# A change to a kernel

A Trainium2 kernel in raw Bass. Each change is traced through the code before it is run; then its result is given, and at the end why.

## The inputs

From the reference program:

~~~python
kernel_name = 'mk_seq_postln_d1_jaxref_r8_59e7ca'
~~~

The reference program's inputs, by name, type and shape:

~~~text
L0_attn_x: float32 [32, 256, 128]
L0_attn_W_in: float32 [512, 128]
L0_attn_conv_w: float32 [256, 1, 4]
L0_attn_conv_b: float32 [256]
L0_attn_W_x: float32 [33, 256]
L0_attn_A_log: float32 [256, 16]
L0_attn_D_param: float32 [256]
L0_attn_W_dt: float32 [256, 1]
L0_attn_b_dt: float32 [256]
L0_attn_W_out: float32 [128, 256]
L0_ffn_w1_w: float32 [512, 128]
L0_ffn_w1_s: float32 [512]
L0_ffn_w2_w: float32 [512, 128]
L0_ffn_w2_s: float32 [512]
L0_ffn_h1_w: float32 [512, 512]
L0_ffn_h1_s: float32 [512]
L0_ffn_h2_w: float32 [512, 512]
L0_ffn_h2_s: float32 [512]
L0_ffn_w3_w: float32 [128, 512]
L0_ffn_w3_s: float32 [128]
~~~

## The kernel

This version passes the check below. Parts that the changes do not touch are left out, as marked.

~~~python
from contextlib import ExitStack
import numpy as np
import concourse.bass as bass
from concourse import mybir
F32 = mybir.dt.float32
ALU = mybir.AluOpType
ACT = mybir.ActivationFunctionType
P = 128
SEQS, SEQ, DM = 32, 256, 128
DI, NS, TAPS = 256, 16, 4
NC = DI // P
HID = 512
NH = HID // P
TB = 512
NT = TB // P
PER = TB // SEQ
NB = SEQS * SEQ // TB
SN, SD = 8, 16
NG = NS // SN
GT = 4
GROUPS = NG * DI // SD // GT
TILES = GROUPS * GT
STEPS = TILES // 2
HALF = STEPS // NC
PARITIES = 2
LOADS = NC * PARITIES
# ... lines 27 to 29 left out
P_PAIRS = 4
# ... lines 31 to 35 left out
def decay_slot(b, u):
    return (TILES * b + u) % DA_RING
def taps_before(b):
    return 3 * b if b < 2 else 6 + (3 - POOL_TAPS) * (b - 2)
def states_of(k):
    return (0, 0, 1, 1, 1, 1, 0, 0)[k]
def build(nc, xT, win, wx, chp, alog, cwrow, sel, rep, wout, w1, w2, h1, h2, w3, scales, w3s, cent_in, ident_in, out):
    with ExitStack() as ctx:
# ... lines 44 to 47 left out
        def sem(name):
            return ctx.enter_context(nc.semaphore(name))
        win_sb = sb("win_sb", [P, 2 * DI])
        wx_sb = sb("wx_sb", [P, NC, 2 * NS + 1])
        wout_sb = sb("wout_sb", [P, NC, DM])
        w1_sb = sb("w1_sb", [P, HID])
        w2_sb = sb("w2_sb", [P, HID])
        h1_sb = sb("h1_sb", [P, NH, HID])
        h2_sb = sb("h2_sb", [P, NH, HID])
        w3_sb = sb("w3_sb", [P, NH, DM])
        chp_sb = sb("chp_sb", [P, NC, CHP])
        sc_sb = sb("sc_sb", [P, 1])
        negA = sb("negA", [P, TILES])
        sel_sb = sb("sel_sb", [P, PARITIES, 2 * SD])
        ident, cent = sb("ident", [P, P]), sb("cent", [P, P])
        mhalf, eps = sb("mhalf", [P, NT]), sb("eps", [P, NT])
        xT_sb = sb("xT_sb", [P, TB])
        xres = sb("xres", [P, TB])
        conv = sb("conv", [P, NC, TB])
        xs = sb("xs", [P, 2, NC, TB])
        zs = sb("zs", [P, 2, NC, TB])
        rows = sb("rows", [P, P])
        dts = sb("dts", [P, NC, TB])
        xds = sb("xds", [P, NC, TB])
        soft = xds
        brep = sb("brep", [P, NG, TB])
        crep = sb("crep", [P, 2, NG, TB])
        dtr = sb("dtr", [P, DT_SLOTS, GT, TB])
        xdr = sb("xdr", [P, XD_SLOTS, GT, TB])
# ... lines 77 to 82 stand in the diff
        diagD = x1[:].rearrange("p (a c) b -> p a c b", a=2)[:, 1, :, :]
        rep_sb = gT[:, 1, 0:PARITIES * P].rearrange("p (e m) -> p e m", e=PARITIES)
        x1T = sb("x1T", [P, 2, TB])
        hid = sb("hid", [P, NH, TB])
        g1 = sb("g1", [P, NH, TB])
        up = g1
        g2 = hid
        srow = g1
        xtap = hid[:, 1:TAPS, :]
        xtap0 = [hid[:, 0, :], gT[:, 1, :]]
        yo = sb("yo", [P, NT, DM])
        w3_raw = yo[:].rearrange("p a b -> p (a b)")
        wc1 = yo
        var1, ve1, rs1 = sb("var1", [P, NT]), sb("ve1", [P, NT]), sb("rs1", [P, NT])
        var2, ve2, rs2 = sb("var2", [P, NT]), sb("ve2", [P, NT]), sb("rs2", [P, NT])
        scr_rows = nc.dram_tensor("scr_rows", [2, 2 * NS, TB], F32, kind="Internal").ap()
        scr_dt = nc.dram_tensor("scr_dt", [2, NC, GT, PARITIES, SD, TB], F32, kind="Internal").ap()
        scr_xd = nc.dram_tensor("scr_xd", [2, NC, GT, PARITIES, SD, TB], F32, kind="Internal").ap()
        U = [ps(f"U{i}", [P, TB]) for i in range(2)]
        X = ps("X", [P, TB])
        GY = ps("GY", [P, 3 + NC, TB])
        G, Y = [GY[:, i, :] for i in range(3)], [GY[:, 3 + c, :] for c in range(NC)]
# ... lines 105 to 110 stand in the diff
                                                         sem("s_w3p"), sem("s_w3c"))
        s_pre0, s_soft0 = sem("s_pre0"), sem("s_soft0")
        s_dt0, s_xd0 = sem("s_dt0"), sem("s_xd0")
        s_xT, s_xT1, s_xres = sem("s_xT"), sem("s_xT1"), sem("s_xres")
        s_ip, s_conv0, s_tap, s_c1, s_xs = sem("s_ip"), sem("s_conv0"), sem("s_tap"), sem("s_c1"), sem("s_xs")
        s_xtap0, s_tap0 = sem("s_xtap0"), sem("s_tap0")
        s_conv1, s_xtap, s_tap1 = sem("s_conv1"), sem("s_xtap"), sem("s_tap1")
        s_z, s_zc, s_zs = sem("s_z"), sem("s_zc"), sem("s_zs")
        s_pr, s_rows, s_store = sem("s_pr"), sem("s_rows"), sem("s_store")
        s_b = [sem(f"s_b{g}") for g in range(NG)]
        s_c = [[sem(f"s_c{par}{g}") for g in range(NG)] for par in range(2)]
        s_dtb, s_pre, s_soft, s_dt, s_xd = sem("s_dtb"), sem("s_pre"), sem("s_soft"), sem("s_dt"), sem("s_xd")
        s_dts = [sem(f"s_dts{c}") for c in range(NC)]
        s_xds = [sem(f"s_xds{c}") for c in range(NC)]
        s_dtr = [[sem(f"s_dtr{i}{q}") for q in range(GT)] for i in range(DT_SLOTS)]
        s_xdr = [[sem(f"s_xdr{i}{q}") for q in range(GT)] for i in range(XD_SLOTS)]
        s_rdt, s_rxd = sem("s_rdt"), sem("s_rxd")
        s_X, s_start = sem("s_X"), sem("s_start")
        s_dA, s_u, s_h, s_p, s_y = sem("s_dA"), sem("s_u"), sem("s_h"), sem("s_p"), sem("s_y")
        s_gate, s_op = sem("s_gate"), sem("s_op")
        s_var1, s_rs1, s_x1, s_x1t, s_x1c = sem("s_var1"), sem("s_rs1"), sem("s_x1"), sem("s_x1t"), sem("s_x1c")
        s_ga, s_sg, s_up, s_upc, s_hid = sem("s_ga"), sem("s_sg"), sem("s_up"), sem("s_upc"), sem("s_hid")
        s_h1, s_g1, s_h2, s_g2, s_w3 = sem("s_h1"), sem("s_g1"), sem("s_h2"), sem("s_g2"), sem("s_w3")
        s_w3t, s_yoa = sem("s_w3t"), sem("s_yoa")
        s_var2, s_rs2, s_yo, s_out = sem("s_var2"), sem("s_rs2"), sem("s_yo"), sem("s_out")
        def halves(x):
            return x.rearrange("p (s t) -> p s t", s=PER)
        def flat(x):
            return x.rearrange("p a b -> p (a b)")
        def x_of(b):
            return x1T[:, 1, :] if b == 1 else xT_sb[:]
        def tile_of(x, t):
            return x[:, t * P:(t + 1) * P]
# ... lines 144 to 149 stand in the diff
        BGATE = (G2, G1, Y1, G2)
        BUP = (Y1, G2, G1, Y1)
        BH1 = (G0, G1, G2, Y0)
        BH2 = (G1, G2, G0, G1)
        BH1_2 = (GY[:, 0:2, :], GY[:, 2:4, :])
        BH2_2 = (GY[:, 1:3, :], GY[:, 0:2, :])
        BLAST = (U[0][:], U[1][:], X[:], Y0)
        def bank_in(b):
            return G0 if b < 2 else Y0
# ... lines 159 to 164 left out
        def load_of(b, k):
            c, i = divmod(k, GROUPS // NC)
# ... lines 167 to 169 left out
        def slot_of(b, k, slots):
            c, e, _ = load_of(b, k)
            return group_no(b, c, e) % slots
        def loads_up_to(b, k, slots):
            c, e, _ = load_of(b, k)
# ... lines 175 to 181 left out
        def _(sp):
            def load_xT(b):
                sp.dma_start(x_of(b), xT[:, bass.ts(b, TB)]).then_inc(s_xT1 if b == 1 else s_xT, 16)
            def store_rows(b, ts):
                for t in ts:
                    sp.dma_start(rows_of(b, t), rows[t * 2 * NS:(t + 1) * 2 * NS, :]).then_inc(s_store, 16)
            def spread_C(b, gs):
                for g in gs:
                    piece = scr_rows[b % 2, NS + g * SN:NS + (g + 1) * SN, :]
                    sp.dma_start(crep[:, b % 2, g, :], piece.unsqueeze(0).to_broadcast([SD, SN, TB])).then_inc(s_c[b % 2][g], 16)
            def spread_B(b, g):
# ... lines 193 to 195 left out
                sp.dma_start(brep[:, g, :], piece.unsqueeze(0).to_broadcast([SD, SN, TB])).then_inc(s_b[g], 16)
            def store_steps(b, c, scr, x, s_stored):
                sp.dma_start(scr[b % 2, c].rearrange("q e d t -> (q e d) t"), x[:, c, :]).then_inc(s_stored[c], 16)
            def spread_steps(b, c, e, scr, o, s_o):
                slot = group_no(b, c, e) % len(s_o)
                for q in range(GT):
# ... lines 202 to 210 stand in the diff
            load_xT(1)
            sp.dma_start(flat(srow[:, 0:3, :]), scales[:, 0:3 * HID].to_broadcast([P, 3 * HID])).then_inc(s_weights, 16)
            sp.dma_start(w1_sb[:], w1).then_inc(s_weights, 16)
            sp.dma_start(w2_sb[:], w2).then_inc(s_weights, 16)
            sp.dma_start(h1_sb[:], h1.rearrange("(c p) m -> p c m", p=P)).then_inc(s_weights, 16)
            sp.wait_ge(s_rows, 1)
            store_rows(0, range(0, NT, 2))
            sp.wait_ge(s_store, 16 * NT)
# ... lines 219 to 223 left out
            store_steps(0, 0, scr_xd, xds, s_xds)
# ... lines 225 to 232 left out
            store_steps(0, 1, scr_xd, xds, s_xds)
# ... lines 234 to 244 left out
            sp.dma_start(srow[:, 3, :], scales[:, 3 * HID:4 * HID].to_broadcast([P, HID])).then_inc(s_weights2, 16)
            sp.dma_start(h2_sb[:], h2.rearrange("(c p) m -> p c m", p=P)).then_inc(s_weights2, 16)
            def run(j, scan, intake, front, back, tail):
                I, A, F, T = j + 2, j + 1, j - 1, j - 2
                if scan:
                    if j > 0:
                        sp.wait_ge(s_dA, TILES * j)
                        spread_steps(j, 1, 1, scr_dt, dtr, s_dtr)
                        sp.wait_ge(s_u, TILES * j)
# ... lines 254 to 257 left out
                if intake:
                    sp.wait_ge(s_c1, A + 1)
                    sp.wait_ge(s_z, 2 * A + 2)
                    load_xT(I)
                if scan and j > 0:
                    sp.wait_ge(s_u, TILES * j + 3 * GT)
                    spread_steps(j, 1, 1, scr_xd, xdr, s_xdr)
                if front:
                    sp.wait_ge(s_rows, A + 1)
                    store_rows(A, range(NT))
# ... lines 268 to 270 left out
                    store_steps(A, 0, scr_xd, xds, s_xds)
                    sp.wait_ge(s_dts[0], 16 * (A + 1))
                    sp.wait_ge(s_dA, TILES * j + 4 * GT)
                    spread_steps(A, 0, 0, scr_dt, dtr, s_dtr)
                    sp.wait_ge(s_store, 16 * NT * (A + 1))
                    spread_B(A, 0)
                    sp.wait_ge(s_xds[0], 16 * (A + 1))
                    sp.wait_ge(s_u, TILES * j + 4 * GT)
# ... lines 279 to 284 left out
                    store_steps(A, 1, scr_xd, xds, s_xds)
                    sp.wait_ge(s_u, TILES * j + 7 * GT)
# ... lines 287 to 299 left out
                if front:
                    sp.wait_ge(s_dts[1], 16 * (A + 1))
                    sp.wait_ge(s_dA, TILES * j + 7 * GT)
# ... lines 303 to 307 left out
        def _(pool):
# ... lines 309 to 311 left out
            def times_dt(b, c):
                pool.wait_ge(s_dt, 2 * b + 1 + c)
                pool.wait_ge(s_xs, 2 * b + 1 + c)
                if b > 0:
                    pool.wait_ge(s_xds[c], 16 * b)
                nc.gpsimd.tensor_tensor(xds[:, c, :], dts[:, c, :], xs[:, b % 2, c, :], ALU.mult).then_inc(s_xd, 1)
            def output_term(b, v):
                g = states_of(v // 2)
                if v in (0, HALF // 2):
                    pool.wait_ge(s_c[b % 2][g], 16 * (b // 2 + 1))
                if v >= P_PAIRS or b > 0:
                    pool.wait_ge(s_y, GROUPS * b + (v - P_PAIRS) // 2 + 1)
                pool.wait_ge(s_h, TILES * b + 2 * v + 2)
                hs, qs = 2 * (v % H_PAIRS), 2 * (v % P_PAIRS)
                nc.gpsimd.tensor_tensor(pb[:, qs:qs + 2, :], hb[:, hs:hs + 2, :],
                                        crep[:, b % 2, g:g + 1, :].to_broadcast([P, 2, TB]), ALU.mult).then_inc(s_p, 1)
            def rsqrt(var, ve, rs, s_var, n_var, s_rs, n_rs, ts=slice(0, NT)):
# ... lines 329 to 332 left out
            def add_tap0(b, i):
                pool.wait_ge(s_conv0, b + 1)
                pool.wait_ge(s_xtap0, POOL_TAPS * (b - 2) + i + 1)
                if i > 0:
                    pool.wait_ge(s_tap0, POOL_TAPS * (b - 2) + i)
                s = TAPS - 1 - i
                acc = halves(conv[:, 0, :])[:, :, s:SEQ]
                nc.gpsimd.tensor_tensor(acc, acc, halves(xtap0[i])[:, :, 0:SEQ - s], ALU.add).then_inc(s_tap0, 1)
            def scale_plain(w, i):
                pool.wait_ge(s_weights, 16 * 4)
                nc.gpsimd.tensor_tensor(w[:], w[:], srow[:, i, :], ALU.mult).then_inc(s_wsc, 1)
            def scale_hidden(w, i, half):
                pool.wait_ge(*((s_weights, 16 * 4) if i < 3 else (s_weights2, 16 * 2)))
                o = w[:, 2 * half:2 * half + 2, :]
                nc.gpsimd.tensor_tensor(o, o, srow[:, i:i + 1, :].to_broadcast([P, 2, HID]), ALU.mult).then_inc(s_wsc, 1)
            def add_tap(b, s):
                pool.wait_ge(s_xtap, 4 * (b - 2) + s + 1)
                if s > 1:
                    pool.wait_ge(s_tap1, 3 * (b - 2) + s - 1)
                acc = halves(conv[:, 1, :])[:, :, s:SEQ]
                nc.gpsimd.tensor_tensor(acc, acc, halves(xtap[:, s - 1, :])[:, :, 0:SEQ - s], ALU.add).then_inc(s_tap1, 1)
            nc.gpsimd.memset(mhalf[:], -0.5).then_inc(s_zero, 1)
# ... lines 355 to 370 stand in the diff
                    if v == 3 and back:
                        rsqrt(var1, ve1, rs1, s_var1, F + 1, s_rs1, 2 * F + 2)
                    if v == 7 and j == NB + 1:
                        rsqrt(var2, ve2, rs2, s_var2, T + 1, s_rs2, 2 * T + 2, slice(0, 2))
                        rsqrt(var2, ve2, rs2, s_var2, T + 2, s_rs2, 2 * T + 4, slice(2, 4))
                    if v in (7, 8) and back:
                        for m in range(2 * (v - 7), 2 * (v - 7) + 2):
                            pool.wait_ge(s_sg, 4 * F + 1 + m)
                            pool.wait_ge(s_upc, 4 * F + 1 + m)
                            nc.gpsimd.tensor_tensor(hid[:, m, :], hid[:, m, :], up[:, m, :], ALU.mult).then_inc(s_hid, 1)
# ... lines 381 to 383 left out
                        add_dt(A, 0)
                        times_dt(A, 0)
                    if v == 11 and front:
                        add_dt(A, 1)
                    if v == 12 and front:
                        times_dt(A, 1)
# ... lines 390 to 404 stand in the diff
                        scale_hidden(h2_sb, 3, 1)
                    if scan:
                        output_term(j, v)
            rounds(run)
        @block.scalar
        def _(act):
            def decay(b, u):
                k, q = divmod(u, GT)
# ... lines 413 to 417 left out
                    act.wait_ge(s_dtr[slot][q], 16 * loads_up_to(b, k, DT_SLOTS))
                if u >= DA_RING or b > 0:
                    act.wait_ge(s_h, TILES * b + u - DA_RING + 1)
                nc.scalar.activation(halves(dA[:, decay_slot(b, u), :])[:, :, 1:SEQ], halves(BREP[q] if by_product(b, k) else dtr[:, slot, q, :])[:, :, 1:SEQ],
                                     ACT.Exp, scale=negA[:, u:u + 1]).then_inc(s_dA, 1)
            def fill_X(b, i):
# ... lines 424 to 431 stand in the diff
                nc.scalar.activation(conv[:, 0, :], bank_in(b), ACT.Identity, bias=chp_sb[:, 0, CB:CB + 1],
                                     scale=chp_sb[:, 0, CW + TAPS - 1:CW + TAPS]).then_inc(s_conv0, 1)
            def copy_conv(b):
                act.wait_ge(s_c1, b + 1)
                nc.scalar.activation(conv[:, 1, :], bank_c1(b), ACT.Identity, bias=chp_sb[:, 1, CB:CB + 1]).then_inc(s_conv1, 1)
            def tap_first(b):
# ... lines 438 to 440 left out
                for i in range(POOL_TAPS):
                    nc.scalar.activation(xtap0[i], bank_in(b), ACT.Copy, scale=chp_sb[:, 0, CW + i:CW + i + 1]).then_inc(s_xtap0, 1)
            def conv_second(b):
                act.wait_ge(s_c1, b + 1)
                nc.scalar.activation(conv[:, 1, :], bank_c1(b), ACT.Identity, bias=chp_sb[:, 1, CB:CB + 1],
                                     scale=chp_sb[:, 1, CW + TAPS - 1:CW + TAPS]).then_inc(s_xtap, 1)
                if b > 2:
                    act.wait_ge(s_h1, 4 * (b - 3) + 4)
                for s in range(1, TAPS):
                    k = TAPS - 1 - s
                    nc.scalar.activation(xtap[:, s - 1, :], bank_c1(b), ACT.Copy,
                                         scale=chp_sb[:, 1, CW + k:CW + k + 1]).then_inc(s_xtap, 1)
            def silu_conv(b, c):
                if c == 0:
                    act.wait_ge(s_tap, taps_before(b + 1))
                elif b < 2:
                    act.wait_ge(s_conv1, b + 1)
                else:
                    act.wait_ge(s_tap1, 3 * b - 3)
                nc.scalar.activation(xs[:, b % 2, c, :], conv[:, c, :], ACT.Silu).then_inc(s_xs, 1)
            def copy_z(b, c):
                act.wait_ge(s_z, 2 * b + 1 + c)
                nc.scalar.activation(zs[:, b % 2, c, :], BZ, ACT.Copy).then_inc(s_zc, 1)
            def silu_z(b):
                act.wait_ge(s_zc, 2 * b + 2)
                z = flat(zs[:, b % 2, :, :])
# ... lines 467 to 475 stand in the diff
                act.wait_ge(s_xds[c], 16 * b)
                act.wait_ge(s_xd, 2 * b - 1 + c)
                for f, o in ((ACT.Abs, soft), (ACT.Relu, dts)):
                    if between is not None and f == ACT.Relu:
                        between()
                    nc.scalar.activation(o[:, c, :], BDT, f, bias=chp_sb[:, c, BD:BD + 1],
# ... lines 482 to 487 left out
            def softplus_part(c, f):
                o = soft if f == ACT.Abs else dts
                nc.scalar.activation(o[:, c, :], BDT0, f, bias=chp_sb[:, c, BD:BD + 1],
                                     scale=chp_sb[:, c, WD:WD + 1]).then_inc(s_pre0, 1)
            def softplus_rest(c):
                act.wait_ge(s_pre0, 2 * c + 2)
                nc.scalar.activation(soft[:, c, :], soft[:, c, :], ACT.Exp, scale=-1.0).then_inc(s_soft0, 1)
                act.wait_ge(s_soft0, 2 * c + 1)
                nc.scalar.activation(soft[:, c, :], soft[:, c, :], ACT.Ln, bias=1.0).then_inc(s_soft0, 1)
            def start_sum(b, c):
                act.wait_ge(s_gate, 2 * b - 1 + c)
                act.wait_ge(s_xs, 2 * b + 1 + c)
# ... lines 500 to 503 left out
                nc.scalar.activation(Y[c], xs[:, b % 2, c, :], ACT.Copy, scale=chp_sb[:, c, DP:DP + 1]).then_inc(s_start, 1)
            def gelu(o, bank2, s_in, s_done, b, m, n):
                if o is g2 and b + 3 < NB:
# ... lines 507 to 511 left out
                    last = nc.scalar.activation(o[:, t, :], bank_of(t), ACT.Square, scale=DM ** -0.5,
                                                accum_out=var[:, t:t + 1])
                last.then_inc(s_done, 1)
            nc.scalar.dma_start(win_sb[:], win).then_inc(s_win, 16)
            nc.scalar.dma_start(chp_sb[:], chp).then_inc(s_chp, 16)
            nc.scalar.dma_start(negA[:], alog).then_inc(s_alog, 16)
# ... lines 518 to 544 stand in the diff
            fill_X(0, 0)
            for u in range(GT, AHEAD):
                decay(0, u)
            def run(j, scan, intake, front, back, tail):
                I, A, F, T = j + 2, j + 1, j - 1, j - 2
                for v in range(STEPS):
                    if v == 9 and scan and not front:
# ... lines 552 to 558 stand in the diff
                        copy_rows(A)
                        softplus_lines(A, 0)
                        softplus_logs(A, 0)
                    for u in (2 * v + AHEAD, 2 * v + AHEAD + 1):
                        if u < TILES and scan:
                            decay(j, u)
                        if u >= TILES and front:
                            decay(A, u - TILES)
                        if u == 32 and back and scan:
                            gelu(g1, flat(BH1_2[0]), s_h1, s_g1, F, 0, 2)
                            gelu(g1, flat(BH1_2[1]), s_h1, s_g1, F, 2, 2)
                        if u == 34 and front:
                            fill_X(A, 0)
                    if v == 11 and back and not scan:
                        for m in range(NH):
                            gelu(g1, BH1[m], s_h1, s_g1, F, m, 1)
                    if v == 3 and scan:
                        fill_X(j, 1)
                    if v == 3 and back:
                        act.wait_ge(s_op, F + 1)
                        variances(x1, lambda t: tile_of(BOUT, t), var1, range(NT), s_var1)
                    if v == 12 and j == 0:
                        act.wait_ge(s_raw, 16 * 3)
                        act.wait_ge(s_sc, 16)
                        nc.scalar.activation(w3_raw, w3_raw, ACT.Copy, scale=sc_sb[:]).then_inc(s_w3x, 1)
                    if v == 13 and j == 0:
                        act.wait_ge(s_wop, 1)
                        nc.scalar.activation(flat(wout_sb[:]), G0[:, 0:DI], ACT.Copy).then_inc(s_wo, 1)
                    if v == 14 and j == 0:
                        act.wait_ge(s_w3p, 1)
                        nc.scalar.activation(flat(w3_sb[:]), G0, ACT.Copy).then_inc(s_w3c, 1)
# ... lines 590 to 613 left out
                    if v == 5 and front and not back:
                        silu_conv(A, 0)
                        silu_conv(A, 1)
# ... lines 617 to 619 left out
                    if v == 5 and back:
                        act.wait_ge(s_x1t, F + 1)
                        nc.scalar.activation(x1T[:, F % 2, :], BX1, ACT.Copy).then_inc(s_x1c, 1)
                    if v == 6:
# ... lines 624 to 627 left out
                        if j == NB + 1:
                            act.wait_ge(s_out, 16 * T)
                            for t in range(NT):
# ... lines 631 to 636 left out
                            nc.scalar.activation(yo[:, 3, :], BLAST[3][:, 0:P], ACT.Copy, scale=rs2[:, 3:4]).then_inc(s_yoa, 1)
                        if front and back:
                            act.wait_ge(s_tap, taps_before(A + 1))
                            act.wait_ge(s_tap1, 3 * A - 3)
                            nc.scalar.activation(flat(xs[:, A % 2, :, :]), flat(conv[:]), ACT.Silu).then_inc(s_xs, 2)
                        for m in range(NH) if back else ():
# ... lines 643 to 645 left out
                            nc.scalar.activation(up[:, m, :], BUP[m], ACT.Copy).then_inc(s_upc, 1)
                            if m == 1 and tail:
# ... lines 648 to 650 left out
                                variances(yo, lambda t: tile_of(BW3, t), var2, range(NT), s_var2)
# ... lines 652 to 658 left out
                    if v == 15 and intake and not back:
                        conv_second(I)
            rounds(run)
        @block.vector
        def _(dve):
            def taps(b):
                moved = POOL_TAPS if b > 1 else 0
                for s in range(1, TAPS - moved):
                    k = TAPS - 1 - s
# ... lines 668 to 673 left out
                    nc.vector.scalar_tensor_tensor(out=acc, in0=halves(bank_in(b))[:, :, 0:SEQ - s],
                                                   scalar=chp_sb[:, 0, CW + k:CW + k + 1], in1=acc,
                                                   op0=ALU.mult, op1=ALU.add).then_inc(s_tap, 1)
            def gate(b, c):
                dve.wait_ge(s_y, GROUPS * b + GROUPS // NC * (c + 1))
                dve.wait_ge(s_zs, b + 1)
                if c == 1 and 2 <= b + 2 < NB:
                    dve.wait_ge(s_tap0, POOL_TAPS * (b + 1))
                if b > 0:
                    dve.wait_ge(s_op, b)
                nc.vector.tensor_tensor(gT[:, c, :], Y[c], zs[:, b % 2, c, :], ALU.mult).then_inc(s_gate, 1)
            def scaled(o, bank, rs, s_rs, n_rs):
# ... lines 686 to 691 stand in the diff
            taps(0)
# ... lines 693 to 698 stand in the diff
            dve.wait_ge(s_xs, 2)
            nc.vector.tensor_tensor(xds[:, 0, :], dts[:, 0, :], xs[:, 0, 0, :], ALU.mult).then_inc(s_xd, 1)
            def run(j, scan, intake, front, back, tail):
                I, A, F, T = j + 2, j + 1, j - 1, j - 2
                for v in range(STEPS):
                    if scan:
                        if v == 5 and back:
                            scaled(x1, BOUT, rs1, s_rs1, 2 * F + 2).then_inc(s_x1, 1)
                        k, q = divmod(2 * v, GT)
                        c, e, fresh = load_of(j, k)
                        slot = slot_of(j, k, XD_SLOTS)
                        if by_product(j, k):
                            dve.wait_ge(s_b[states_of(k)], 16)
                        elif v == 6 and j == 0:
# ... lines 713 to 724 stand in the diff
                                nc.vector.tensor_tensor(U[i][:], X[:], xdr[:, slot, q + i, :], ALU.mult).then_inc(s_u, 1)
                        if v == 9 and tail:
                            scaled(yo, BW3, rs2, s_rs2, 2 * T + 2).then_inc(s_yo, 1)
                        if v == 10:
                            gate(j, 0)
                        if v >= H_PAIRS or j > 0:
                            dve.wait_ge(s_p, STEPS * j + v - H_PAIRS + 1)
                        for i in range(2):
                            u = 2 * v + i
                            dve.wait_ge(s_dA, TILES * j + u + 1)
                            dve.wait_ge(s_u, TILES * j + u + 1)
                            nc.vector.tensor_tensor_scan(hb[:, 2 * (v % H_PAIRS) + i, :], dA[:, decay_slot(j, u), :], U[i][:],
                                                         0.0, ALU.mult, ALU.add).then_inc(s_h, 1)
# ... lines 738 to 743 left out
                    if v == 5 and j == NB + 1:
                        dve.wait_ge(s_rs2, 2 * T + 2)
                        for t in range(2):
                            last = nc.vector.tensor_scalar(yo[:, t, :], BLAST[t][:, 0:P], rs2[:, t:t + 1], None, ALU.mult)
                        last.then_inc(s_yo, 1)
                        dve.wait_ge(s_rs2, 2 * T + 4)
                        nc.vector.tensor_scalar(yo[:, 2, :], BLAST[2][:, 0:P], rs2[:, 2:3], None, ALU.mult).then_inc(s_yo, 1)
# ... lines 751 to 753 left out
                        scaled(yo, BW3, rs2, s_rs2, 2 * T + 2).then_inc(s_yo, 1)
            rounds(run)
        @block.tensor
        def _(pe):
            def in_proj(b):
                pe.wait_ge(s_xT1 if b == 1 else s_xT, 16 * max(b, 1) if b != 1 else 16)
# ... lines 760 to 765 stand in the diff
                last.then_inc(s_c1, 1)
            def in_proj1(b):
                pe.wait_ge(s_xT, 16 * b)
                nc.tensor.matmul(bank_c1(b), win_sb[:, P:DI], x_of(b), start=True, stop=True).then_inc(s_c1, 1)
# ... lines 770 to 782 stand in the diff
                for c in range(NC):
                    last = nc.tensor.matmul(BDT if b else BDT0, wx_sb[:, c, 2 * NS:2 * NS + 1].to_broadcast([P, P]),
                                            xs[:, b % 2, c, :], start=(c == 0), stop=(c == NC - 1))
                last.then_inc(s_dtb, 1)
            def start_sum(b, c):
                pe.wait_ge(s_xs, 2 * b + 1 + c)
                nc.tensor.matmul(Y[c], diagD[:, c, :], xs[:, b % 2, c, :], start=True, stop=False,
                                 skip_group_check=True).then_inc(s_start, 1)
            def sum_group(b, k):
                c, e, _ = load_of(b, k)
                if k % (GROUPS // NC) == 0:
                    pe.wait_ge(s_start, 2 * b + 1 + c)
                pe.wait_ge(s_p, STEPS * b + 2 * k + 2)
                for q in range(GT):
                    rows32 = slice(q * 2 * SD, (q + 1) * 2 * SD)
                    last = nc.tensor.matmul(GY[rows32, 3 + c, :], sel_sb[:, e, :], pb[:, (GT * k + q) % (2 * P_PAIRS), :],
                                            start=False, stop=(k % (GROUPS // NC) == GROUPS // NC - 1),
                                            skip_group_check=True, tile_position=(0, q * 2 * SD))
                last.then_inc(s_y, 1)
            def hidden(to, w, m, x, s_x, s_done, b):
                for k in range(NH):
                    if m == 0:
                        pe.wait_ge(s_x, 4 * b + 1 + k)
                    last = nc.tensor.matmul(to, w[:, k, m * P:(m + 1) * P], x[:, k, :], start=(k == 0), stop=(k == NH - 1))
                last.then_inc(s_done, 1)
            def gate_proj(b, m):
                nc.tensor.matmul(BGATE[m], w1_sb[:, m * P:(m + 1) * P], x1T[:, b % 2, :], start=True, stop=True).then_inc(s_ga, 1)
            def up_proj(b, m):
                nc.tensor.matmul(BUP[m], w2_sb[:, m * P:(m + 1) * P], x1T[:, b % 2, :], start=True, stop=True).then_inc(s_up, 1)
            def down_last(b):
                for t in range(NT):
                    nc.tensor.matmul(BLAST[t][:, 0:P], tile_of(x1T[:, b % 2, :], t), ident[:], is_transpose=True, start=True, stop=False,
                                     skip_group_check=True)
                pe.wait_ge(s_g2, 4 * b + 4)
                for t in range(NT):
                    for k in range(NH):
                        last = nc.tensor.matmul(BLAST[t][:, 0:P], tile_of(g2[:, k, :], t), w3_sb[:, k, :],
                                                start=False, stop=(k == NH - 1), skip_group_check=True)
                    last.then_inc(s_w3t, 1)
            def add_x1(b):
                pe.wait_ge(s_g2, 4 * b + 3)
                for t in range(NT):
                    nc.tensor.matmul(tile_of(BW3, t), tile_of(x1T[:, b % 2, :], t), ident[:], is_transpose=True, start=(t == 0), stop=False,
                                     skip_group_check=True)
            def down(b):
                pe.wait_ge(s_w3c, 1)
                pe.wait_ge(s_g2, 4 * b + 4)
                for k in range(NH):
                    for t in range(NT):
                        last = nc.tensor.matmul(tile_of(BW3, t), tile_of(g2[:, k, :], t), w3_sb[:, k, :],
                                                start=False, stop=(k == NH - 1), skip_group_check=True)
                last.then_inc(s_w3, 1)
            def out_proj(b):
                pe.wait_ge(s_wo, 1)
                pe.wait_ge(s_xres, 16 * b + 16)
                pe.wait_ge(s_gate, 2 * b + 2)
                for t in range(NT):
                    nc.tensor.matmul(tile_of(BOUT, t), tile_of(xres[:], t), cent[:], start=(t == 0), stop=False, skip_group_check=True)
                for t in range(NT):
                    for c in range(NC):
                        last = nc.tensor.matmul(tile_of(BOUT, t), tile_of(gT[:, c, :], t), wout_sb[:, c, :],
                                                start=False, stop=(c == NC - 1), skip_group_check=True)
                last.then_inc(s_op, 1)
            def turn_x1(b):
                pe.wait_ge(s_x1, b + 1)
# ... lines 848 to 864 stand in the diff
                replicate(0, q, dts, s_rdt)
# ... lines 866 to 871 stand in the diff
                    pe.wait_ge(s_u, GT * k + q + 1)
                    replicate(1 - k % PARITIES, q, dts, s_rdt)
            pe.wait_ge(s_ident, 16)
            pe.wait_ge(s_diag, NC)
            pe.wait_ge(s_sel, 16)
            def run(j, scan, intake, front, back, tail):
                I, A, F, T = j + 2, j + 1, j - 1, j - 2
                for v in range(STEPS):
# ... lines 880 to 883 left out
                    if v == 1 and j == 0:
                        pe.wait_ge(s_u, 3 * GT - 3)
                        in_proj(1)
                        pe.wait_ge(s_u, 3 * GT - 2)
                        in_conv(1)
                        pe.wait_ge(s_u, 3 * GT - 1)
# ... lines 890 to 893 left out
                    if v == 0 and tail and j != NB:
                        hidden(BH2[1], h2_sb, 1, g1, s_g1, s_h2, T)
                    if v == 1 and tail and j != NB:
                        if front:
                            pe.wait_ge(s_xtap, 4 * A - 4)
                        hidden(BH2[2], h2_sb, 2, g1, s_g1, s_h2, T)
# ... lines 900 to 912 left out
                    if v == 3 and tail:
                        pe.wait_ge(s_g2, 4 * T + 1)
                        hidden(BH2[3], h2_sb, 3, g1, s_g1, s_h2, T)
# ... lines 916 to 918 left out
                    if v == 4 and back:
                        turn_x1(F)
                    if v == 4 and tail:
                        if j == NB + 1:
                            down_last(T)
                        else:
# ... lines 925 to 930 stand in the diff
                            last = nc.tensor.matmul(tile_of(G0, c), wout_raw[:, c * P:(c + 1) * P], cent[:], start=(c == 0),
                                                    stop=True, skip_group_check=True)
                        last.then_inc(s_wop, 1)
                    if v == 13 and j == 0:
                        pe.wait_ge(s_w3x, 1)
                        pe.wait_ge(s_wo, 1)
                        for k in range(NH):
                            last = nc.tensor.matmul(tile_of(G0, k), w3_raw[:, k * P:(k + 1) * P], cent[:], start=(k == 0),
                                                    stop=True, skip_group_check=True)
                        last.then_inc(s_w3p, 1)
                    if v == 6 and back:
# ... lines 942 to 948 left out
                        if not tail:
                            pe.wait_ge(s_rows, j + 1)
# ... lines 951 to 973 left out
                    if v == 9 and back:
# ... lines 975 to 979 left out
                        hidden(BH1[0], h1_sb, 0, hid, s_hid, s_h1, F)
# ... lines 981 to 983 left out
                    if v == 10 and back:
                        if front:
                            pe.wait_ge(s_rows, A + 1)
                        hidden(BH1[1], h1_sb, 1, hid, s_hid, s_h1, F)
                    if v == 10 and back:
                        if front:
                            pe.wait_ge(s_pre, 4 * A)
                        hidden(BH1[2], h1_sb, 2, hid, s_hid, s_h1, F)
                    if v == (13 if back else 15) and intake:
                        if back:
                            pe.wait_ge(s_g1, 4 * F + 1)
# ... lines 995 to 1005 stand in the diff
                            pe.wait_ge(s_gate, 2 * j + 1)
                        hidden(BH1[3], h1_sb, 3, hid, s_hid, s_h1, F)
                    if v == 14 and back:
                        pe.wait_ge(s_g1, 4 * F + 2)
                        if j == 1:
                            pe.wait_ge(s_wsc, 6)
                        hidden(BH2[0], h2_sb, 0, g1, s_g1, s_h2, F)
                    if v == 15 and j == NB - 1:
                        hidden(BH2[1], h2_sb, 1, g1, s_g1, s_h2, F)
                        hidden(BH2[2], h2_sb, 2, g1, s_g1, s_h2, F)
            rounds(run)
def kernel(L0_attn_x, L0_attn_W_in, L0_attn_conv_w, L0_attn_conv_b, L0_attn_W_x, L0_attn_A_log, L0_attn_D_param,
# ... lines 1018 to 1023 left out
    def chan(a, k):
        return arr(a).reshape(NC, P, k).transpose(1, 0, 2)
    x = arr(L0_attn_x).reshape(SEQS * SEQ, DM)
    chp = np.concatenate([chan(L0_attn_conv_w, TAPS), chan(L0_attn_conv_b, 1), chan(L0_attn_D_param, 1),
                          chan(L0_attn_W_dt, 1), chan(L0_attn_b_dt, 1)], axis=2)
    by_tile = arr(L0_attn_A_log).reshape(NC, GT, PARITIES, SD, NG, SN)
    alog = np.stack([by_tile[k // (GROUPS // NC), q, k % PARITIES, :, states_of(k), :].reshape(P)
                     for k in range(GROUPS) for q in range(GT)], axis=1)
    sel = np.zeros((SD, SN, PARITIES, PARITIES, SD), dtype=np.float32)
# ... lines 1033 to 1035 left out
    rep = np.tile(sel.reshape(P, PARITIES, 2 * SD).transpose(2, 1, 0), (GT, 1, 1))
    cwrow = arr(L0_attn_conv_w).reshape(DI, TAPS)[P:].T.reshape(1, TAPS * P)
    scales = np.concatenate([arr(s).reshape(HID) for s in (L0_ffn_w1_s, L0_ffn_w2_s, L0_ffn_h1_s, L0_ffn_h2_s)])
    ins = {
        "xT": x.T, "win": arr(L0_attn_W_in).T, "wx": arr(L0_attn_W_x).T, "chp": chp, "alog": alog,
        "cwrow": cwrow, "sel": sel.reshape(P, PARITIES, 2 * SD), "rep": rep,
# ... lines 1042 to 1055 left out
~~~

## The check

Each version is built for the chip and then run in the instruction-level simulator with its race detector on. The run must end, and the outputs must be finite and agree with the reference within bounds. A version can fail by a data race, a semaphore race, a deadlock, NaN or inf, wrong values, a read of memory that it has not written, or a refusal by the build. The simulator fills memory that was never written with NaN and refuses most reads of bytes that still belong to an earlier tile.

## Change 1, to the kernel above

~~~diff
--- before.py
+++ after.py
@@ -77,6 +77,7 @@
         dA = sb("dA", [P, DA_RING, TB])
         hb = sb("hb", [P, 2 * H_PAIRS, TB])
         pb = sb("pb", [P, 2 * P_PAIRS, TB])
+        zeros = pb[:, 2 * P_PAIRS - 1, 0:2 * P]
         gT = sb("gT", [P, NC, TB])
         x1 = sb("x1", [P, NT, DM])
         wout_raw = x1[:].rearrange("p a b -> p (a b)")[:, 0:DI]
@@ -105,6 +106,7 @@
         s_win, s_chp, s_ident, s_wx, s_weights = (sem("s_win"), sem("s_chp"), sem("s_ident"), sem("s_wx"),
                                                   sem("s_weights"))
         s_alog, s_cw, s_wc1, s_sel, s_diag, s_rep = sem("s_alog"), sem("s_cw"), sem("s_wc1"), sem("s_sel"), sem("s_diag"), sem("s_rep")
+        s_warm = sem("s_warm")
         s_zero, s_aexp, s_aneg = sem("s_zero"), sem("s_aexp"), sem("s_aneg")
         s_wsc, s_weights2 = sem("s_wsc"), sem("s_weights2")
         s_sc, s_raw, s_w3x, s_wop, s_wo, s_w3p, s_w3c = (sem("s_sc"), sem("s_raw"), sem("s_w3x"), sem("s_wop"), sem("s_wo"),
@@ -144,6 +146,7 @@
         G0, G1, G2, Y0, Y1 = G + Y
         BROWS0, BDT0 = U[1][:], U[0][:]
         BREP = (G0, G1, G2, Y1)
+        BFIRST = (X[:], Y0)
         BROWS, BDT = G1, G2
         BZ = G2
         BOUT, BX1, BW3 = Y1, Y1, G0
@@ -202,9 +205,9 @@
                     piece = scr[b % 2, c, q, e]
                     sp.dma_start(o[:, slot, q, :], piece.unsqueeze(1).to_broadcast([SD, SN, TB])).then_inc(s_o[slot][q], 16)
             load_xT(0)
-            sp.dma_start(rep_sb, rep).then_inc(s_rep, 16)
             sp.dma_start(wc1[:], cwrow.to_broadcast([P, TAPS * P])).then_inc(s_cw, 16)
             sp.dma_start(wx_sb[:], wx.rearrange("(c p) m -> p c m", p=P)).then_inc(s_wx, 16)
+            sp.dma_start(rep_sb, rep).then_inc(s_rep, 16)
             sp.dma_start(ident[:], ident_in).then_inc(s_ident, 16)
             sp.dma_start(sel_sb[:], sel).then_inc(s_sel, 16)
             sp.dma_start(sc_sb[:], w3s).then_inc(s_sc, 16)
@@ -355,16 +358,16 @@
             nc.gpsimd.memset(eps[:], EPS).then_inc(s_zero, 1)
             pool.wait_ge(s_win, 16)
             pool.wait_ge(s_cw, 16)
-            nc.gpsimd.tensor_tensor(wc1[:], wc1[:], win_sb[:, P:DI].unsqueeze(1).to_broadcast([P, TAPS, P]), ALU.mult).then_inc(s_wc1, 1)
-            scale_plain(w1_sb, 0)
-            scale_plain(w2_sb, 1)
-            scale_hidden(h1_sb, 2, 0)
-            scale_hidden(h1_sb, 2, 1)
+            for k in (2, 0):
+                o = wc1[:, k:k + 2, :]
+                nc.gpsimd.tensor_tensor(o, o, win_sb[:, P:DI].unsqueeze(1).to_broadcast([P, 2, P]), ALU.mult).then_inc(s_wc1, 1)
             pool.wait_ge(s_soft0, 4)
             pool.wait_ge(s_dt, 1)
             nc.gpsimd.tensor_tensor(dts[:, 1, :], dts[:, 1, :], soft[:, 1, :], ALU.add).then_inc(s_dt, 1)
             pool.wait_ge(s_xd, 1)
             times_dt(0, 1)
+            scale_plain(w1_sb, 0)
+            scale_plain(w2_sb, 1)
             def run(j, scan, intake, front, back, tail):
                 I, A, F, T = j + 2, j + 1, j - 1, j - 2
                 for v in range(STEPS):
@@ -390,15 +393,17 @@
                     if v == 15 and intake and back:
                         for i in range(POOL_TAPS):
                             add_tap0(I, i)
-                    if v == 0 and j == 1:
+                    if v == 14 and j == 0:
                         for i in range(POOL_TAPS):
-                            add_tap0(A, i)
+                            add_tap0(I, i)
                     if v == 0 and front and back:
                         add_tap(A, 1)
                     if v == 1 and front and back:
                         add_tap(A, 2)
                     if v == 2 and front and back:
                         add_tap(A, 3)
+                    if v in (3, 6) and j == 0:
+                        scale_hidden(h1_sb, 2, (3, 6).index(v))
                     if v == 13 and j == 0:
                         scale_hidden(h2_sb, 3, 0)
                     if v == 15 and j == 0:
@@ -424,8 +429,7 @@
                 g = i % 2
                 if i < 2:
                     act.wait_ge(s_b[g], 16 * (b + 1))
-                if b > 0 or i > 0:
-                    act.wait_ge(s_u, TILES * b + (0, 2 * GT, 6 * GT)[i])
+                act.wait_ge(s_u, TILES * b + (0, 2 * GT, 6 * GT)[i] if b > 0 or i > 0 else 1)
                 nc.scalar.activation(X[:], brep[:, g, :], ACT.Copy).then_inc(s_X, 1)
             def conv_first(b):
                 act.wait_ge(s_ip, b + 1)
@@ -467,9 +471,8 @@
                 nc.scalar.activation(z, z, ACT.Silu).then_inc(s_zs, 1)
             def copy_rows(b):
                 act.wait_ge(s_pr, b + 1)
-                if b > 0:
-                    act.wait_ge(s_store, 16 * NT * b)
-                nc.scalar.activation(rows[:], (BROWS if b else BROWS0)[:, 0:P], ACT.Copy).then_inc(s_rows, 1)
+                act.wait_ge(s_store, 16 * NT * b)
+                nc.scalar.activation(rows[:], BROWS[:, 0:P], ACT.Copy).then_inc(s_rows, 1)
             def softplus_lines(b, c, between=None):
                 act.wait_ge(s_dtb, b + 1)
                 act.wait_ge(s_dts[c], 16 * b)
@@ -518,27 +521,26 @@
             act.preload_act_table_set("silu_and_others")
             act.wait_ge(s_chp, 16)
             conv_first(0)
+            silu_conv(0, 0)
             act.wait_ge(s_c1, 1)
             nc.scalar.activation(xs[:, 0, 1, :], bank_c1(0), ACT.Silu, bias=chp_sb[:, 1, CB:CB + 1]).then_inc(s_xs, 1)
             act.sem_inc(s_conv1, 1)
-            silu_conv(0, 0)
             act.preload_act_table_set("natural_log_exp_and_others")
-            copy_rows(0)
             act.wait_ge(s_rows, 1)
             for t in range(1, NT, 2):
                 nc.scalar.dma_start(rows_of(0, t), rows[t * 2 * NS:(t + 1) * 2 * NS, :]).then_inc(s_store, 16)
+            act.wait_ge(s_dtb, 1)
+            softplus_part(0, ACT.Abs)
+            softplus_part(0, ACT.Relu)
+            softplus_rest(0)
+            softplus_part(1, ACT.Abs)
+            softplus_part(1, ACT.Relu)
             act.wait_ge(s_alog, 16)
             nc.scalar.activation(negA[:], negA[:], ACT.Exp).then_inc(s_aexp, 1)
             act.wait_ge(s_aexp, 1)
             nc.scalar.mul(negA[:], negA[:], -1.0).then_inc(s_aneg, 1)
+            act.wait_ge(s_zero, 3)
             act.wait_ge(s_aneg, 1)
-            act.wait_ge(s_dtb, 1)
-            softplus_part(0, ACT.Abs)
-            softplus_part(0, ACT.Relu)
-            softplus_rest(0)
-            act.wait_ge(s_zero, 3)
-            softplus_part(1, ACT.Abs)
-            softplus_part(1, ACT.Relu)
             for u in range(GT):
                 decay(0, u)
             softplus_rest(1)
@@ -552,7 +554,7 @@
                         fill_X(j, 2)
                     if v == 15 and intake and back:
                         conv_second(I)
-                    if v == (13 if back else 14) and intake:
+                    if v == (13 if back else 12) and intake:
                         conv_first(I)
                         tap_first(I)
                     if v == 7 and front:
@@ -686,6 +688,7 @@
                 dve.wait_ge(s_rs, n_rs)
                 rows = bank.rearrange("p (t m) -> p t m", t=NT)
                 return nc.vector.tensor_tensor(o[:], rows, rs[:].unsqueeze(2).to_broadcast([P, NT, DM]), ALU.mult)
+            nc.vector.memset(zeros, 0.0).then_inc(s_warm, 1)
             starts = dA[:].rearrange("p r (s t) -> p (r s) t", s=PER)[:, :, 0:1]
             nc.vector.memset(starts, 0.0).then_inc(s_zero, 1)
             dve.wait_ge(s_chp, 16)
@@ -693,6 +696,8 @@
             dve.wait_ge(s_ident, 16)
             for c in range(NC):
                 nc.vector.tensor_scalar(diagD[:, c, :], ident[:], chp_sb[:, c, DP:DP + 1], None, ALU.mult).then_inc(s_diag, 1)
+            dve.wait_ge(s_pr, 1)
+            nc.vector.tensor_copy(rows[:], BROWS0[:, 0:P]).then_inc(s_rows, 1)
             dve.wait_ge(s_soft0, 2)
             nc.vector.tensor_tensor(dts[:, 0, :], dts[:, 0, :], soft[:, 0, :], ALU.add).then_inc(s_dt, 1)
             dve.wait_ge(s_dt, 1)
@@ -713,12 +718,14 @@
                             dve.wait_ge(s_X, 2)
                         elif v in (0, 4, 12):
                             dve.wait_ge(s_X, 3 * j + 1 + (0, 4, 12).index(v))
+                        if v == 0 and j == 0:
+                            dve.wait_ge(s_pre0, 4)
                         for i in range(2):
                             if v > 0 or j > 0:
                                 dve.wait_ge(s_h, TILES * j + 2 * v + i - 1)
                             if by_product(j, k):
                                 dve.wait_ge(s_rxd, 2 * v + i + 1)
-                                nc.vector.tensor_tensor(U[i][:], BREP[q + i], brep[:, states_of(k), :], ALU.mult).then_inc(s_u, 1)
+                                nc.vector.tensor_tensor(U[i][:], BFIRST[i] if j == 0 and v == 0 else BREP[q + i], brep[:, states_of(k), :], ALU.mult).then_inc(s_u, 1)
                             else:
                                 if fresh:
                                     dve.wait_ge(s_xdr[slot][q + i], 16 * loads_up_to(j, k, XD_SLOTS))
@@ -760,6 +767,8 @@
                 nc.tensor.matmul(bank_in(b), win_sb[:, 0:P], x_of(b), start=True, stop=True).then_inc(s_ip, 1)
             def in_conv(b):
                 for s in range(TAPS):
+                    if b == 0 and s % 2 == 0:
+                        pe.wait_ge(s_wc1, s // 2 + 1)
                     last = nc.tensor.matmul(halves(bank_c1(b))[:, :, s:SEQ], wc1[:, TAPS - 1 - s, :],
                                             halves(x_of(b))[:, :, 0:SEQ - s], start=(s == 0), stop=(s == TAPS - 1),
                                             skip_group_check=True)
@@ -770,13 +779,13 @@
             def z_proj(b, c):
                 nc.tensor.matmul(BZ, win_sb[:, DI + c * P:DI + (c + 1) * P], x_of(b), start=True, stop=True).then_inc(s_z, 1)
             def rows_proj(b):
-                for c in (0, 1) if b else (1, 0):
-                    pe.wait_ge(s_xs, (2 * b + 1 + c) if b else 2 - c)
+                for c in range(NC):
+                    pe.wait_ge(s_xs, 2 * b + 1 + c)
                     for t in range(NT):
                         quarter = slice(t * 2 * NS, (t + 1) * 2 * NS)
                         last = nc.tensor.matmul((BROWS if b else BROWS0)[quarter, 0:P], wx_sb[:, c, 0:2 * NS],
-                                                tile_of(xs[:, b % 2, c, :], t), start=(c == (0 if b else 1)),
-                                                stop=(c == (1 if b else 0)), skip_group_check=True,
+                                                tile_of(xs[:, b % 2, c, :], t), start=(c == 0),
+                                                stop=(c == NC - 1), skip_group_check=True,
                                                 tile_position=(0, t * 2 * NS))
                 last.then_inc(s_pr, 1)
             def dt_proj(b):
@@ -848,17 +857,22 @@
                 for t in range(NT):
                     last = nc.tensor.transpose(tile_of(BX1, t), x1[:, t, :], ident[:])
                 last.then_inc(s_x1t, 1)
-            def replicate(e, q, x, s_o):
+            def replicate(e, q, x, s_o, to=None):
                 rows32 = slice(q * 2 * SD, (q + 1) * 2 * SD)
-                nc.tensor.matmul(BREP[q], rep_sb[rows32, e, :], x[rows32, 0, :], start=True, stop=True,
+                nc.tensor.matmul(BREP[q] if to is None else to, rep_sb[rows32, e, :], x[rows32, 0, :], start=True, stop=True,
                                  skip_group_check=True, tile_position=(q * 2 * SD, 0)).then_inc(s_o, 1)
+            def keep_warm(n):
+                pe.wait_ge(s_warm, 1)
+                for _ in range(n):
+                    nc.tensor.matmul(Y0[:, 0:2 * P], zeros[:, 0:P], zeros[:, 0:2 * P], start=True, stop=True)
+            keep_warm(3)
             pe.wait_ge(s_win, 16)
             in_proj(0)
-            pe.wait_ge(s_wc1, 1)
             in_conv(0)
             pe.wait_ge(s_wx, 16)
             rows_proj(0)
             dt_proj(0)
+            keep_warm(5)
             pe.wait_ge(s_rep, 16)
             pe.wait_ge(s_dt, 1)
             for q in range(GT):
@@ -866,6 +880,9 @@
             pe.wait_ge(s_xd, 1)
             for k in range(3):
                 for q in range(GT):
+                    if k == 0 and q < 2:
+                        replicate(0, q, xds, s_rxd, BFIRST[q])
+                        continue
                     pe.wait_ge(s_dA, GT * k + q + 1)
                     replicate(k % PARITIES, q, xds, s_rxd)
                 for q in range(GT) if k < 2 else ():
@@ -925,6 +942,9 @@
                             add_x1(T)
                     if v == 4 and tail and j <= NB:
                         down(T)
+                    if v == 12 and intake and not back:
+                        pe.wait_ge(s_gate, 2 * j + 1)
+                        in_proj(I)
                     if v == 12 and j == 0:
                         pe.wait_ge(s_raw, 16 * 3)
                         for c in range(NC):
@@ -995,11 +1015,8 @@
                         else:
                             pe.wait_ge(s_w3c, 1)
                         in_proj1(I)
-                    if v == 13 and intake:
-                        if back:
-                            pe.wait_ge(s_g1, 4 * F + 4)
-                        else:
-                            pe.wait_ge(s_gate, 2 * j + 1)
+                    if v == 13 and intake and back:
+                        pe.wait_ge(s_g1, 4 * F + 4)
                         in_proj(I)
                     if v == 12 and back:
                         if scan:
~~~

### Trace

1. Hunks in order.
- `zeros` is pb slot 7, columns 0:256. `s_warm` is new. `BFIRST = (X, Y0)` is new.
- The `rep_sb` DMA moves behind wc1 and wx.
- Pool: wc1 is scaled in halves (s_wc1 reaches 2). w1 and w2 scaling moves after `times_dt(0, 1)`, and h1 scaling moves to j=0, v=3 and 6. `add_tap0(2)` moves from j=1 v=0 to j=0 v=14.
- ACT: `fill_X(0,0)` waits s_u≥1. `copy_rows(0)` goes, the start-up order changes, and conv_first/tap_first(2) move from v=14 to v=12.
- DVE: memset of zeros, copy of U1 into rows, wait s_pre0≥4, and the first two products read BFIRST.
- PE: split s_wc1 waits, rows_proj order, keep_warm on Y0, first two xds replicas into X and Y0, and in_proj(2) from v=13 to v=12.

2. wc1 halves. Pool runs k=2 (taps 2,3), then k=0 (taps 0,1). `in_conv(0)` at s=0 waits 1 and reads wc1[3], then wc1[2]; at s=2 it waits 2 and reads wc1[1], wc1[0]. Each tap is scaled before its read. `in_conv(1)` follows on the same queue.

3. zeros. DVE writes all 128 partitions and 256 columns, and `pe.wait_ge(s_warm, 1)` precedes the reads. The operands are [128,128] stationary and [128,256] moving in fp32, with 256 output columns inside one bank, which is legal. Could Pool overwrite slot 7 early? output_term(0,3) writes slots 6 and 7 after s_h≥8. Those scans need s_u, which needs s_rxd, incremented by matmuls issued after keep_warm(5). The Trainium skill's TensorE page says matmuls complete in program order, so the reads are over.

4. keep_warm on Y0. The first three come before any other PE work. The five come after rows_proj(0), which waited s_xs≥2. If the unprinted `bank_c1(0)` were Y0 or X, ACT's Silu read of it is already counted. bank_in(0) is G0, dt_proj uses U0, and rows uses U1. No collision follows.

5. Start-up order on ACT. `silu_conv(0,0)` waits s_tap≥3 (taps_before(1)=3), supplied by DVE taps(0). It gives s_xs=1, and the bank_c1 Silu gives 2. rows_proj(0) now waits 1 for c=0 and 2 for c=1, with start on c=0 and stop on c=1. The numbering matches.

6. rows. DVE waits s_pr≥1 and copies U1 into rows, making s_rows=1. SP and ACT both wait for that before storing. ACT's later copy_rows(1) waits s_store≥64 and gives s_rows=2, after ACT itself waited for 1. No increment can be mistaken. DVE reaches the copy after ident, chp and diag; none of these depends on ACT past the Silus.

7. Does DVE overwrite U0 while ACT still reads BDT0? Formerly the s_dA wait before the first xds replica held this back, and it no longer applies to q=0,1. The new `dve.wait_ge(s_pre0, 4)` counts Abs and Relu for c=0 and c=1, which are all four reads of U0. For U1, the copy was DVE's own. ACT waited s_rows≥1 before those four activations, so s_pre0≥4 covers it as well.

8. First products. PE after s_xd≥1 writes X (q=0) and Y0 (q=1), s_rxd 1 and 2. DVE at v=0 waits 1 and 2 and reads BFIRST[0], BFIRST[1]. At v=1 it reads BREP[2], BREP[3] with s_rxd 3, 4. The data matches. Y0's earlier writer is full-array keep_warm; the row-tile replica comes after other matmuls and a semaphore wait on the dts result, and its bank is used by no other row tile then.

9. Is G0 overwritten before decay(0,0) has read it? In k=0, q=0 and 1 skip s_dA, but q=2 and 3 wait s_dA≥3 and ≥4 before the `1 - k % PARITIES` replicas. So G0 and G1, holding dts parity 0, were read by decays 0 and 1. At k=1 the waits are s_dA 5..8 and s_u 5..8, as before. Both inner loops end with s_u≥8 seen, so a later start of Y[0] in `run` follows DVE's read of Y0.

10. X. ACT's fill_X(0,0) writes X after `s_u ≥ 1`, which is DVE's read of X. Does this loop? s_u=1 needs s_rxd 1, s_pre0 4 and s_b. ACT issues the s_pre0 parts before the decays and fill_X, and PE needs only s_rep, s_dt 1 and s_xd 1, which come from softplus_rest(0). No cycle. The j=0 consumer of X waits s_X≥2 at v=6, the second fill, which waits s_u≥8.

11. decays at start. negA is computed after the softplus parts and before decay(0,0), with s_aneg and s_zero≥3 waited. zeros increments s_warm, not s_zero, so the total stays 3.

12. in_proj(2) at v=12. bank_in(2)=Y0; it waits s_gate≥1, the read of Y0 by gate(0,0), and s_xT≥32. The gate needs s_y≥4, hence s_p≥8, Pool v≤7. ACT at v=12 waits s_ip≥3. decay(0,·) up to u=22+AHEAD+1 is already issued, so DVE v=10 is not starved. silu_z(0) and z_proj(1,·) sit in unprinted lines; had they been placed later than v=12 this would stall, and nothing printed shows it.

13. tap_first(2) writes hid[:,0] and gT[:,1]. rep_sb lives in gT[:,1]; all replicas precede in_proj(2) on PE, and s_ip≥3 covers them. hid has no earlier printed reader at j=0. conv[:,0] of block 1 was read by silu_conv(1,0) on ACT at v=5.

14. Pool add_tap0(2) at v=14 waits s_conv0≥3 and s_xtap0 1.., from ACT v=12. PE at v=12 needs no Pool round past 13 on the printed lines. gate(0,1) waits s_tap0≥POOL_TAPS before overwriting gT[:,1], and that now arrives earlier. DVE taps(2)'s wait is unprinted; the increments keep their values.

15. Weight scaling. s_wsc order stays w1, w2, h1a, h1b, h2a, h2b, total 6. srow[:,2] is g1[:,2]; its next writer is the up copy at j=1. That follows out_proj(0), s_gate 2, s_y 8 and s_p 16, so after Pool's v=15. Closed.

16. Weighing: no certain fault was met. The riskiest access is the early product into U0 and the replicas into X and Y0; these are closed by `dve.wait_ge(s_pre0, 4)`, the s_u≥1 of fill_X and the s_u≥8 that PE has seen. The remaining doubt is a stall around v=12 through unprinted lines. The forecast is a pass.

Verdict before the run: it passes the check (chance of passing: 84 in 100).

### Result

The version passed the check.

## Why change 1 passed

A near version failed with a data race:

~~~text
PsumBankConflict: PSUM bank conflict (core 0): DVE WRITE(U0) and the earlier Activation READ(U0) both use PSUM bank 0, partitions 0-31, and nothing orders them: the earlier instruction is Activation instruction #14 and engine DVE is only synchronized with Activation instructions through #12.
Prior Instruction I-2731 : ACT Activation out=[dt.float32@dts_set+512:[[1024, 128], [1, 512]]] in=[dt.float32@U0_set:[[512, 128], [1, 512]], dt.float32@chp_sb_set+15:[[16, 128], [1, 1]], dt.float32@chp_sb_set+14:[[16, 128], [1, 1]], 0] func=ActivationFunctionType.Relu  update:S[s_pre0]++1
[cut]
~~~

From that version to this one:

~~~diff
--- before.py
+++ after.py
@@ -719,4 +719,6 @@
                         elif v in (0, 4, 12):
                             dve.wait_ge(s_X, 3 * j + 1 + (0, 4, 12).index(v))
+                        if v == 0 and j == 0:
+                            dve.wait_ge(s_pre0, 4)
                         for i in range(2):
                             if v > 0 or j > 0:
~~~

The change sends the first two `xds` replicas to `BFIRST` and skips `pe.wait_ge(s_dA, GT * k + q + 1)` for them. That wait had protected U0. `s_dA` 1 comes from `decay(0, 0)`, which ACT issues after both halves of `softplus_part(1, ...)`, and DVE's first product waits on the replica.

Without it, `s_rxd` 1 needs only `s_dt` and `s_xd` at 1, so DVE's latest knowledge of ACT is `s_soft0` 2, the Ln of `softplus_rest(0)`.

The near version lacked only `dve.wait_ge(s_pre0, 4)`. Its message pairs a DVE write of U0 with the Relu writing `dts_set+512` with operands `chp_sb_set+15` and `+14`, which is the c=1 Relu. That is ACT instruction #14, two behind #12, with the c=1 Abs between them. `s_pre0` gets exactly four increments, one per read of U0, so 4 covers the last.

The deciding rule is in the message: accesses by two engines to one PSUM bank and quadrant must be ordered. The Trainium skill's PSUM page agrees for the chip, where a ScalarE read against a VectorE write raises `PSUM_COLLISION`. No chip run of either version is shown (not run).

The trace in hindsight. The forecast was right. Step 7 decided it: it saw that the dropped `s_dA` wait had protected U0, and closed the hole with `s_pre0` 4, the line that the near version lacks. Steps 4, 12 and 14 leaned on left-out lines: the bank of `bank_c1(0)`, the places of `z_proj` and `silu_z`, and the wait inside `taps(2)`. The pass settles the feared stall around v=12 and those orderings for the checker; it says nothing about the chip.

To carry over. When a replica is sent to another PSUM bank and its semaphore wait is skipped, list every access that the wait also ordered further on, here the consumer's write into a bank still being read. Then check that a new wait counts the last of those reads.
